# A change to a kernel

A Trainium2 kernel in raw Bass. Each change is traced through the code before it is run; then its result is given, and at the end why.

## The inputs

From the reference program:

~~~python
kernel_name = 'mk_xattn_ffn_d2_seqx_r4_88db03'
~~~

The reference program's inputs, by name, type and shape:

~~~text
x: float32 [8, 512, 256]
ctx_1024: float32 [8, 512, 256]
mask_BxS2_bf1: bool [8, 512]
L0_xattn_Wq: float32 [256, 256]
L0_xattn_bq: float32 [256]
L0_xattn_Wk: float32 [256, 256]
L0_xattn_bk: float32 [256]
L0_xattn_Wv: float32 [256, 256]
L0_xattn_bv: float32 [256]
L0_xattn_Wo: float32 [256, 256]
L0_xattn_bo: float32 [256]
L0_ffn_gate_w: float32 [16, 256]
L0_ffn_e_bias: float32 [16]
L0_ffn_gate_proj: float32 [16, 128, 256]
L0_ffn_up_proj: float32 [16, 128, 256]
L0_ffn_down_proj: float32 [16, 256, 128]
L0_ffn_shared_gate_w: float32 [128, 256]
L0_ffn_shared_up_w: float32 [128, 256]
L0_ffn_shared_down_w: float32 [256, 128]
L1_xattn_gm: float32 [256]
L1_xattn_bm: float32 [256]
L1_xattn_gl: float32 [256]
L1_xattn_bl: float32 [256]
L1_xattn_Wq: float32 [256, 1024]
L1_xattn_Wk: float32 [256, 1024]
L1_xattn_Wv: float32 [256, 1024]
L1_xattn_Wo: float32 [1024, 256]
L1_ffn_gate_w: float32 [8, 256]
L1_ffn_w_gate: float32 [8, 256, 352]
L1_ffn_w_up: float32 [8, 256, 352]
L1_ffn_w_down: float32 [8, 352, 256]
L1_ffn_sw_gate: float32 [256, 704]
L1_ffn_sw_up: float32 [256, 704]
L1_ffn_sw_down: float32 [704, 256]
~~~

## The kernel

This version passes the check below. Parts that the changes do not touch are left out, as marked.

~~~python
from contextlib import ExitStack
import concourse.bass as bass
from concourse import mybir
P = 128
B, S, D = 8, 512, 256
TPB = S // P
NT = B * TPB
DC = D // P
EPS = 1e-5
H0 = 16
HD0 = D // H0
STRIDE = 16
# ... lines 13 to 18 left out
H1, HD1 = 16, 64
INNER = H1 * HD1
KEYS = 2 * S
NKT = KEYS // P
SCALE1 = HD1 ** -0.5
NPAIR = H1 // 2
NQUAD = H1 // 4
# ... lines 26 to 37 left out
HI, LO = 0, 1
PASSES = [(LO, HI), (HI, LO), (HI, HI)]
# ... lines 40 to 42 left out
    def done(self, instruction, by=1):
# ... lines 44 to 49 left out
    def sb(name, shape, dt=F32):
        return ctx.enter_context(nc.sbuf_tensor(name, shape, dt))
# ... lines 52 to 65 left out
def ln_vector(dve, s, n, src, st, mv, ve, rs, dst):
# ... lines 67 to 78 left out
    for t in range(TPB):
        dve.tensor_scalar(dst(t), src(t), mv[:, t, 0:1], rs[:, t:t + 1], ALU.subtract,
                          ALU.mult).then_inc(s["xhat"], 1)
# ... lines 82 to 92 left out
def layer0_attention(nc, io, res, ident):
    with ExitStack() as ctx:
        sb, ps, sem = scope(nc, ctx)
        xT = sb("a_xT", [P, DC, B * S])
        cT = sb("a_cT", [P, DC, B * S])
        with ExitStack() as inner:
# ... lines 99 to 111 left out
            x_turned, c_turned, x_out, c_out = (sem1(f"a_{n}") for n in ("x_turned", "c_turned", "x_out", "c_out"))
            with nc.Block() as block:
# ... lines 114 to 139 left out
                def _(dve):
# ... lines 141 to 146 left out
                    def emit(b, i, k):
# ... lines 148 to 150 left out
                        dve.tensor_copy(xT[:, :, bass.ds(b * S, S)], px[k][:, :, :]).then_inc(x_out, 1)
# ... lines 152 to 154 left out
                def _(act):
                    for k in range(2):
                        act.copy(ahead[:, 2 + k:3 + k], ident[:, 0:1]).then_inc(c_out, 1)
                    def emit(b, i, k):
# ... lines 159 to 161 left out
                        act.copy(cT[:, :, bass.ds(b * S, S)], pc[k][:, :, :]).then_inc(c_out, 1)
# ... lines 163 to 183 left out
        with ExitStack() as inner:
            sb2, ps2, sem2 = scope(nc, inner)
            w = {n: sb2(f"a_w{n}", [P, DC, D]) for n in "qkvo"}
            bias = {n: sb2(f"a_b{n}", [P, DC]) for n in "qkv"}
            bqs = sb2("a_bqs", [P, DC])
            bo = sb2("a_bo", [P, D])
            own = sb2("a_own", [P, S // 2])
# ... lines 191 to 195 left out
            pr = sb2("a_pr", [P, 2, S])
# ... lines 197 to 199 left out
            PT = sb2("a_PT", [P, 4, S])
            OT = sb2("a_OT", [P, DC, S])
# ... lines 202 to 204 left out
            mrow = sb2("a_mrow", [B, KEYS], F32R)
# ... lines 206 to 208 left out
            pT = ps2("a_pT", [P, 2, S])
            (w_in, own_ready, bqs_ready, k_done, k_ready, v_done, v_ready, vk_turned, vk_ready, q_done, q_ready,
             s_done, max_ready, shifted, exp_ready, sum_ready, rcp_ready, probs_ready, p_turned, p_ready, pv_done,
             o_ready, y_done, y_added, biased) = (sem2("a_" + n) for n in (
# ... lines 213 to 220 stand in the diff
                @block.sync
                def _(sp):
                    for n in "qkvo":
                        sp.dma_start(w[n][:, :, :], io[f"w{n}0"]).then_inc(w_in, 16)
                    for n in "qkv":
                        sp.dma_start(bias[n][:, :], io[f"b{n}0"]).then_inc(w_in, 16)
# ... lines 227 to 232 stand in the diff
                    pool.wait_ge(own_ready, 1)
                    v = own[:, :].rearrange("p (h j) -> p h j", j=KPH)
                    pool.affine_select(out=v, in_=v, compare_op=ALU.is_ge, fill=0.0, base=0,
                                       pattern=[[-HD0, H0 // 2], [0, KPH]], channel_multiplier=1).then_inc(own_ready, 1)
# ... lines 237 to 240 left out
                    for b in range(B):
                        r = res[:, b * TPB:(b + 1) * TPB, :]
                        pool.tensor_tensor(r, r, bo[:, :].rearrange("p (o d) -> p o d", o=1).to_broadcast([P, TPB, D]),
                                           ALU.add).then_inc(biased, 1)
                    pool.dma_start(m8[:, :], io["mask"]).then_inc(m_in, 16)
                    pool.wait_ge(m_in, 16)
                    pool.memset(mrow[:, S:KEYS].bitcast(F32), 0.0).then_inc(m_ready, 1)
                    pool.tensor_scalar(mrow[:, 0:S].rearrange("b (h j) -> b j h", j=KPH),
                                       m8[:, :].rearrange("b (j h) -> b j h", h=STRIDE), -1.0, MASKED, ALU.add, ALU.mult
                                       ).then_inc(m_ready, 1)
                    pool.wait_ge(m_ready, 2)
                    pool.dma_start(io["mask_bias"], mrow[:, :].bitcast(F32)).then_inc(m_out, 16)
                    pool.wait_ge(wr_in, 48)
                    for q in range(NQUAD):
                        hi = wq[:, HI, :, :, :].rearrange("p w c n -> p (w c) n")
                        src = wr[:, :, :, q * 256:(q + 1) * 256].rearrange("p w c n -> p (w c) n")
                        if q:
                            pool.wait_ge(wq_out, 16 * q)
                        pool.tensor_copy(hi, src).then_inc(wq_hi, 1)
                        pool.wait_ge(wq_hi, q + 1)
                        pool.tensor_tensor(wq[:, LO, :, :, :].rearrange("p w c n -> p (w c) n"), src, hi.bitcast(F32),
                                           ALU.subtract).then_inc(wq_lo, 1)
                        pool.wait_ge(wq_lo, q + 1)
                        pool.dma_start(io["w_split"][q].rearrange("p a w c n -> p (a w c n)"),
                                       wq[:, :, :, :, :].rearrange("p a w c n -> p (a w c n)").bitcast(F32)
                                       ).then_inc(wq_out, 16)
                    pool.wait_ge(m_out, 16)
                    pool.wait_ge(wq_out, 16 * NQUAD)
                @block.tensor
                def _(pe):
# ... lines 271 to 297 left out
                    def scores(b, k, qt):
# ... lines 299 to 306 left out
                        last.then_inc(s_done, 1)
# ... lines 308 to 363 left out
                def _(dve):
# ... lines 365 to 370 left out
                    def keys_values(b, m, done, ready, n, out):
# ... lines 372 to 374 left out
                        for c in range(DC):
                            dve.scalar_tensor_tensor(out[:, c, :], pKV[:, m, c * 256:(c + 1) * 256],
                                                     bias[n][:, c:c + 1], own[:, :], ALU.add,
                                                     ALU.mult).then_inc(ready, 1)
                    def shift(b, qt):
                        n, k = TPB * b + qt + 1, qt % 2
                        dve.wait_ge(s_done, n)
                        dve.tensor_reduce(mx[:, k, :], heads(pS[:, k, :]), AX.X, ALU.max).then_inc(max_ready, 1)
                        dve.wait_ge(max_ready, n)
                        dve.tensor_tensor(heads(sc[:, k, :]), heads(pS[:, k, :]), each(mx[:, k, :]),
                                          ALU.subtract).then_inc(shifted, 1)
# ... lines 386 to 469 left out
def moe_routes(nc, io, res, ident, XH, Wt, tag, E, route, rows=None):
    with ExitStack() as ctx:
        sb, ps, sem = scope(nc, ctx)
# ... lines 473 to 475 left out
        st = sb(f"{tag}_st", [P, TPB, 6])
# ... lines 477 to 562 left out
def chosen(dve, c, v, E, top, beats, rank, sel):
    v3, r3 = (x.rearrange("p (g e) -> p g e", e=E) for x in (v, rank))
# ... lines 565 to 590 left out
    n = c.done(dve.tensor_tensor(Wt[:, :, 0:E], sel.rearrange("p (t e) -> p t e", e=E), over(tot, E, "last"),
                                 ALU.mult))
# ... lines 593 to 624 left out
        n = c.done(dve.tensor_tensor(g, g, over(gsel[:, :], PG0, "last"), ALU.mult))
# ... lines 626 to 640 left out
def moe_experts(nc, io, res, ident, XH, Wt, tag, NX, F, source=None, skip=0, column=0, beside=Nothing()):
# ... lines 642 to 649 left out
    with ExitStack() as ctx:
        sb, ps, sem = scope(nc, ctx)
# ... lines 652 to 685 left out
        with nc.Block() as block:
# ... lines 687 to 752 left out
            def _(act):
                def split(e, j):
                    act.wait_ge(d_done, e * UPE - UPE + AHEAD if not isinstance(e, int) or e > 1 else AHEAD)
                    act.wait_ge(raw_gu_in, 16 * (e + 1))
                    for m, (out, raw) in enumerate(pieces(j)):
                        if m == 1:
                            act.wait_ge(raw_d_in, 16 * nsplit * (e + 1))
                        act.copy(out[:, HI, :], raw).then_inc(w_hi, 1)
# ... lines 761 to 775 left out
            def _(pool):
                for k in range(AHEAD):
                    pool.memset(ahead[:, k:k + 1], 0.0).then_inc(lo_done, 1)
                def split(e, j):
                    for m, (out, raw) in enumerate(pieces(j)):
                        pool.wait_ge(w_hi, NW * e + m + 1)
                        pool.tensor_tensor(out[:, LO, :], raw, out[:, HI, :].bitcast(F32), ALU.subtract
                                           ).then_inc(w_lo, 1)
# ... lines 784 to 797 left out
            def _(dve):
# ... lines 799 to 802 left out
                def mult(e, j, u):
# ... lines 804 to 829 left out
        sb, ps, sem = scope(nc, ctx)
# ... lines 831 to 834 left out
def route1(nc, io, sb, sem, pl, Wt, logits_done, tag, picked, slots_dram):
# ... lines 836 to 840 left out
    shifted, exp_done, steps = (sem(f"{tag}_{n}") for n in ("shifted", "exp_done", "steps"))
# ... lines 842 to 858 left out
        dve.tensor_tensor(by_token, pl[:, :, :], over(tot[:, :], E1, "last"), ALU.subtract).then_inc(shifted, 1)
# ... lines 860 to 864 left out
        n = c.done(dve.tensor_tensor(by_token, by_token, over(tot[:, :], E1, "last"), ALU.mult))
# ... lines 866 to 878 left out
def layer1_plan(nc, picked, Wt, slot, wk, bexp):
    TE = NT * E1
    with ExitStack() as ctx:
        sb, ps, sem = scope(nc, ctx)
# ... lines 883 to 897 left out
        with nc.Block() as block:
# ... lines 899 to 912 left out
            def _(dve):
# ... lines 914 to 925 left out
                step(dve.tensor_tensor(more, over(total, NT, "last"), over(thr[:, :], E1, "ahead"), ALU.is_gt))
# ... lines 927 to 939 left out
                n_ = prefix(dve, c, cnt, cnt2, E1, lambda a, i, j: v3(a)[:, :, i:j])
# ... lines 941 to 950 left out
        self.rows, self.slot, self.xslots, self.sent = rows, slot, xslots, 0
# ... lines 952 to 965 left out
        self.res, self.slot, self.wk, self.yslots = res, slot, wk, yslots
# ... lines 967 to 1006 left out
def layer1_blocks(nc, io, ident, bexp, xslots, yslots):
    with ExitStack() as ctx:
        sb, ps, sem = scope(nc, ctx)
# ... lines 1010 to 1039 left out
        with nc.Block() as block:
# ... lines 1041 to 1106 left out
            def _(act):
# ... lines 1108 to 1116 left out
                def emit(j, i, k):
# ... lines 1118 to 1124 left out
                    if within(j, 2, NBLK + 1):
# ... lines 1126 to 1128 left out
                        act.copy(y[:, k, :], pY[:, :]).then_inc(y_ready, 1)
                for_blocks(act, emit)
            @block.vector
            def _(dve):
                def emit(j, i, k):
                    if within(j, 0, NBLK - 1):
# ... lines 1135 to 1137 left out
                        dve.tensor_tensor(h[:, k, :], sg[:, k, :], pU[k][:, :], ALU.mult).then_inc(h_ready, 1)
# ... lines 1139 to 1146 left out
def layer1_ffn(nc, io, res, ident):
    xslots = nc.dram_tensor("x_slots", (NBLK * P, D), F32, kind="Internal").ap()
    yslots = nc.dram_tensor("y_slots", (NBLK * P, D), F32, kind="Internal").ap()
    with ExitStack() as ctx:
        sb, ps, sem = scope(nc, ctx)
        Wt = sb("m1_Wt", [P, NT, E1 + NS1])
        XH = sb("m1_XH", [P, 2, DC, B * S], F32R)
        slot = sb("m1_slot", [P, TOPK1, NT], mybir.dt.uint32)
        wk = sb("m1_wk", [P, TOPK1, NT])
        bexp = sb("m1_bexp", [P, NBLK], mybir.dt.int32)
        with ExitStack() as inner:
# ... lines 1158 to 1163 left out
            moe_experts(nc, io, res, ident, XH, Wt, "ea", 1, F1, "e1", 0, E1, Dispatch(sem1, rows, slot, xslots))
        layer1_blocks(nc, io, ident, bexp, xslots, yslots)
        moe_experts(nc, io, res, ident, XH, Wt, "eb", 1, F1, "e1", 1, E1 + 1,
                    Combine(sb, sem, res, slot, wk, yslots, io["out"]))
def layer1_keys_in(nc, io, res, ident, kv):
    with ExitStack() as ctx:
        sb, ps, sem = scope(nc, ctx)
        cin = sb("c_cin", [P, 2, TPB, D])
        xh = sb("c_xh", [P, 2, 2, TPB, D])
        st = sb("c_st", [P, 2, TPB, 6])
# ... lines 1174 to 1184 left out
        with nc.Block() as block:
# ... lines 1186 to 1207 left out
            def _(pool):
                def emit(b, i, k):
                    for m in range(2):
                        pool.wait_ge(y_hi, 2 * b + m + 1)
                        pool.tensor_tensor(ys[:, k, m, LO, :, :], yf[:, k, m, :, :],
                                           ys[:, k, m, HI, :, :].bitcast(F32), ALU.subtract).then_inc(y_lo, 1)
                for_batches(pool, emit)
            @block.scalar
            def _(act):
# ... lines 1217 to 1219 left out
                def emit(b, i, k):
# ... lines 1221 to 1227 left out
                    for m in range(2):
                        act.wait_ge(turned, 2 * b + m + 1)
                        for c in range(DC):
                            act.activation(yf[:, k, m, c, :], px[k][m][:, c, :], ACT.Identity,
                                           bias=gb[:, m, 1, c:c + 1], scale=gb[:, m, 0, c:c + 1]).then_inc(y_done, 1)
                        act.wait_ge(y_done, DC * (2 * b + m + 1))
                        act.copy(ys[:, k, m, HI, :, :], yf[:, k, m, :, :]).then_inc(y_hi, 1)
                for_batches(act, emit)
            @block.vector
            def _(dve):
                def normalise(b, i, k):
# ... lines 1239 to 1259 left out
                    for m in range(2):
                        for t in range(TPB):
                            dve.tensor_scalar(xh[:, k, m, t, :], src[m](t), mv[:, m, t, 0:1], rs[:, m, t:t + 1],
                                              ALU.subtract, ALU.mult).then_inc(xhat, 1)
# ... lines 1264 to 1270 left out
            def _(pe):
                def emit(b, i, k):
# ... lines 1273 to 1275 left out
                    for m in range(2):
                        for t in range(TPB):
                            for c in range(DC):
                                last = pe.transpose(px[k][m][:, c, t * P:(t + 1) * P],
                                                    xh[:, k, m, t, c * P:(c + 1) * P], ident[:, :])
# ... lines 1281 to 1290 stand in the diff
class Step:
    def __init__(self, g, parity, by2, b=None, batch_half=None, off=None):
        self.g, self.parity, self.by2, self.b, self.batch_half, self.off = g, parity, by2, b, batch_half, off
NSTEP = B * NPAIR
def split(u):
    kind = u.rstrip("0123456789")
    return kind, int(u[len(kind):] or 0)
def present(kind, st):
    if not isinstance(st.g, int):
# ... lines 1300 to 1306 stand in the diff
    return st.g < NSTEP
PROLOGUE = "Q KK VV0 VV1 S0 S1 S2 S3 S4 S5 S6 S7 N".split()
def order(st):
    units = PROLOGUE if isinstance(st.g, int) and st.g == -1 else WHOLE[st.parity]
    return [split(u) for u in units if present(split(u)[0], st)]
def slot_of(st, unit):
    units = [split(u) for u in (PROLOGUE if isinstance(st.g, int) and st.g == -1 else WHOLE[st.parity])]
    return [u for u in units if u[0] in SLOTTED].index(unit) % SLOTS
def step_before(st):
    if isinstance(st.g, int) and st.g <= 1:
        return {-1: None, 0: Step(-1, 1, None), 1: Step(0, 0, 0, 0, 0, 0)}[st.g]
    return Step(st.g - 1, 1 - st.parity, st.by2 if st.parity else st.by2 - 1)
# ... lines 1319 to 1322 left out
    earlier = [(st, u) for u in reversed(here[:here.index(unit)])]
# ... lines 1324 to 1334 left out
def use(st, kind):
    if isinstance(st.g, int) and st.g == -1:
        before = 0
    elif isinstance(st.g, int) and st.g == 0:
        before = 1
    elif isinstance(st.g, int) and st.g == NSTEP:
        before = 3 * NSTEP - 1
    else:
        before = 3 * st.g
    return before + bank_uses(st).index(kind) + 1
def for_steps(eng, emit, unroll_halves=False):
    emit(Step(-1, 1, None))
    emit(Step(0, 0, 0, 0, 0, 0))
    def four(b, h):
        for off in range(1, 5):
            emit(Step(8 * b + 4 * h + off, off % 2, 4 * b + 2 * h + off // 2, b, h, off))
# ... lines 1351 to 1354 left out
        else:
            with eng.Fori(0, 2) as h:
                four(b, h)
    four(B - 1, 0)
# ... lines 1359 to 1370 stand in the diff
        biased = sb("d_biased", [P, 2, S])
        turn = sb("d_turn", [P, 2])
        V = [sb(f"d_V{k}", [P, NKT, 256]) for k in range(2)]
        pr = sb("d_pr", [P, NKT, 2, S])
# ... lines 1375 to 1402 stand in the diff
            return slots[slot_of(st, (kind, n))]
        def values_before(st):
            return 0 if isinstance(st.g, int) and st.g == -1 else 2 * st.by2 + 2
        def pair(st):
            if isinstance(st.g, int) and st.g == -1:
                return 0, 0, 0
            return (st.parity + 1) % 2, st.g + 1, st.by2 + (1 if st.parity else 0)
        with nc.Block() as block:
            @block.sync
# ... lines 1412 to 1425 stand in the diff
                    if "KK" in (kind for kind, _ in order(st)):
                        if first or st.off == 0:
                            bb = 0
                        elif st.batch_half == 1 and st.off >= 3:
# ... lines 1430 to 1440 stand in the diff
                                     ).partition_broadcast(P)).then_inc(mask_in[j], 16)
                    for what, _ in order(st):
                        if what == "KK" and not first and not st.parity:
                            sp.wait_ge(kk_done, gp + 1)
                            sp.wait_ge(bank_done, use(st, "Q"))
                            if st.off:
                                k = 1 if st.off == 2 else 0
                                nq = (2 * st.batch_half + (3 if st.off == 2 else 4)) % NQUAD
                                if not (isinstance(st.g, int) and st.g >= NSTEP - 4):
                                    sp.dma_start(W[k][:, :, :, :, :].bitcast(F32), wsp[nq]).then_inc(w_in[k], 16)
                                if st.batch_half == 1 and st.off == 2 and not isinstance(st.b, int):
                                    sp.dma_start(kv[:, :, :, :].bitcast(F32), kv_d[bass.ds(st.b + 1, 1)].rearrange(
                                        "b p a c n -> (b p) a c n")).then_inc(kv_in, 16)
                            else:
                                sp.dma_start(W[0][:, :, :, :, :].bitcast(F32), wsp[2]).then_inc(w_in[0], 16)
                for_steps(sp, emit, unroll_halves=True)
            @block.tensor
            def _(pe):
                pe.wait_ge(set_up, SET_UP)
                def emit(st):
                    first = isinstance(st.g, int) and st.g == -1
                    j, gp, by2 = pair(st)
                    T = None if first else NKT * st.g
                    q = st.parity
                    def bank(kind):
                        n = use(st, kind)
                        if not (isinstance(n, int) and n == 1):
                            pe.wait_ge(bank_read, n - 1)
                    def slot_free(kind, n=0):
                        for s, (k_, m) in slot_before(st, (kind, n)):
                            if k_ == "ST":
                                pe.wait_ge(exp_done, NKT * s.g + m + 1)
                            elif k_ == "S":
                                pe.wait_ge(max_done, MAXES * pair(s)[1] + maxes_before(m + 1))
                            elif k_ == "KK":
                                pe.wait_ge(k_lo, pair(s)[1] + 1)
                            elif k_ == "VV":
                                pe.wait_ge(v_read, values_before(s) + m + 1)
# ... lines 1479 to 1492 left out
                    def outputs(par, s, tt, vb):
                        pe.wait_ge(exp_done, tt + 1)
# ... lines 1495 to 1502 left out
                    for what, n in order(st):
                        if not first and st.off in (1, 3) and what == first_use and n == 0:
                            pe.wait_ge(w_in[wk], 16 * (2 * st.b + st.batch_half) + (16 if st.off == 1 else 32))
                            if st.off == 3:
                                pe.wait_ge(kv_in, 16 * (st.b + st.batch_half + 1))
                        if what == "KK":
# ... lines 1509 to 1511 left out
                            last.then_inc(kk_done, 1)
                        elif what == "Q":
                            bank(what)
                            if first:
                                pe.wait_ge(kv_in, 16)
                                pe.wait_ge(w_in[0], 16)
                            project(pm[:, :], 2, 1).then_inc(bank_done, 1)
                        elif what == "VV":
                            out = slot_free(what, n)
                            for t in range(4):
                                kt = 4 * n + t
                                for c in range(DC):
                                    for m, (xp, wp) in enumerate(PASSES):
                                        last = pe.matmul(out[:, t // 2, (t % 2) * 256:(t % 2 + 1) * 256],
                                                         kv[:, xp, c, kt * P:(kt + 1) * P], W[wk][:, wp, 1, c, :],
                                                         start=(c == 0 and m == 0),
                                                         stop=(c == DC - 1 and m == len(PASSES) - 1))
                            last.then_inc(v_done, 1)
                        elif what == "S":
                            m, qt = n // TPB, n % TPB
                            if n == 0:
                                pe.wait_ge(q_hi, gp + 1)
                                pe.wait_ge(k_hi, gp + 1)
                            out = slot_free(what, n)
                            for h in range(2):
                                last = pe.matmul(out[:, h, :], QH[j][own[h], qt * P:(qt + 1) * P],
# ... lines 1538 to 1546 stand in the diff
                                last = pe.matmul(pm[:, qt * P:(qt + 1) * P], nm[:, q, qt, :], identr[:, :], start=True,
                                                 stop=True)
                            last.then_inc(bank_done, 1)
                        elif what == "ST":
# ... lines 1551 to 1563 stand in the diff
                            if n == 0:
                                pe.wait_ge(o_copied, st.g + 1)
                            outputs(q, n, T + n, vb_now)
                        elif what == "den":
                            bank(what)
                            pe.wait_ge(acc_done, 7 * st.g + 7)
                            for h in range(2):
                                last = pe.matmul(pm[own[h], :], ones[:, :], acc[:, 1 - q, h, :],
# ... lines 1572 to 1595 stand in the diff
                            act.copy(KH[j][:, :].rearrange("p (a n) -> p a n", a=2), slot(st, what)[:, :, :]
                                     ).then_inc(k_hi, 1)
                        elif what == "Q":
                            act.wait_ge(bank_done, use(st, what))
                            if not (isinstance(st.g, int) and st.g <= 0):
                                act.wait_ge(st_done, NKT * st.g)
                            act.mul(QH[j][:, :], pm[:, :], SCALE1).then_inc(q_hi, 1)
                        elif what == "VV":
                            vb = 0 if first else {1: 1, 3: 0}[st.off]
                            act.wait_ge(v_done, values_before(st) + n + 1)
                            if not first:
                                act.wait_ge(pv_done, NKT * st.g + PT)
                            act.copy(V[vb][:, 4 * n:4 * n + 4, :].rearrange("p (a t) n -> p a (t n)", a=2),
                                     slot(st, what, n)[:, :, :]).then_inc(v_read, 1)
                        elif what == "M":
                            act.wait_ge(bank_done, use(st, what))
                            act.copy(QM[:, :], pm[:, :]).then_inc(bank_read, 1)
                        elif what == "den":
                            act.wait_ge(bank_done, use(st, what))
                            act.wait_ge(ot_done, st.g + 1)
# ... lines 1616 to 1626 stand in the diff
                            act.copy(osb[:, q, :], pO[:, :]).then_inc(o_copied, 1)
                for_steps(act, emit)
            @block.vector
            def _(dve):
# ... lines 1631 to 1641 stand in the diff
                                              ALU.subtract).then_inc(k_lo, 1)
                        elif what == "Q":
                            dve.wait_ge(q_hi, gp + 1)
                            dve.scalar_tensor_tensor(QL[j][:, :], pm[:, :], SCALE1, QH[j][:, :].bitcast(F32), ALU.mult,
                                                     ALU.subtract).then_inc(bank_read, 1)
                        elif what == "S":
                            m, qt = n // TPB, n % TPB
# ... lines 1649 to 1655 stand in the diff
                                        dve.wait_ge(max_done, MAXES * gp + 2 * n + h - 1)
                                    elif not (isinstance(gp, int) and gp == 0):
                                        dve.wait_ge(max_done, MAXES * gp)
                                    dve.memset(turn[:, h:h + 1], 0.0)
                                    dve.tensor_tensor_reduce(biased[:, h, :], out[:, h, :], masked[j][:, :], -1.0,
                                                             MASKED, ALU.add, ALU.min,
                                                             nm2[:, j, h * TPB + qt, m:m + 1]).then_inc(max_done, 1)
                            else:
# ... lines 1664 to 1669 stand in the diff
                            dve.tensor_tensor(columns, halves[:, :, :, 0], halves[:, :, :, 1], ALU.min
                                              ).then_inc(max_done, 1)
                        elif what == "r":
                            if n == 0:
                                dve.wait_ge(bank_read, use(st, "den"))
                            quarter = slice(n * P, (n + 1) * P)
                            dve.reciprocal(rb[:, quarter], rb[:, quarter]).then_inc(r_done, 1)
# ... lines 1677 to 1683 stand in the diff
                            r = res[:, bass.ds(TPB * st.b, TPB), :].rearrange("p (a t) d -> p a (t d)", a=2)
                            dve.tensor_tensor(r, r, slot(st, what)[:, :, :], ALU.add).then_inc(y_added, 1)
# ... lines 1686 to 1699 stand in the diff
                    if isinstance(st.g, int) and st.g in (-1, NSTEP):
                        return
                    q = st.parity
                    for s in range(1, NKT):
                        T = NKT * st.g + s
                        pool.wait_ge(exp_done, T + 1)
                        if s == 1:
                            if not (isinstance(st.g, int) and st.g < 2):
                                pool.wait_ge(bank_done, use(step_before(st), "den"))
                            a = pr[:, 0, :, :]
                        else:
                            pool.wait_ge(acc_done, 7 * st.g + s - 1 + 7)
                            a = acc[:, q, :, :]
                        pool.tensor_tensor(acc[:, q, :, :], a, pr[:, s % PT, :, :], ALU.add).then_inc(acc_done, 1)
                for_steps(pool, emit)
# ... lines 1715 to 1727 stand in the diff
            def _(pool):
                pool.memset(ident[:, :], 0.0).then_inc(id_ready, 1)
                pool.wait_ge(id_ready, 1)
                pool.affine_select(out=ident[:, :], in_=ident[:, :], compare_op=ALU.not_equal, fill=1.0, base=0,
                                   pattern=[[-1, P]], channel_multiplier=1).then_inc(id_ready, 1)
        io["out"] = out
        io["w_split"] = nc.dram_tensor("w_split", (NQUAD, P, 2, 3, DC, 256), F32, kind="Internal").ap()
        io["mask_bias"] = nc.dram_tensor("mask_bias", (B, KEYS), F32, kind="Internal").ap()
        for phase in PHASES:
            phase(nc, io, res, ident)
# ... lines 1738 to 1745 left out
def _widths(w):
    return w.reshape(D, NS1, F1).transpose(1, 2, 0)
# ... lines 1748 to 1772 left out
def kernel(**inputs):
# ... lines 1774 to 1778 left out
    arrays, io = {}, {}
    for name, a in laid_out(_np, {k: _np.asarray(v) for k, v in inputs.items()}).items():
        arrays[f"in_{name}_dram"] = a
        io[name] = nc.dram_tensor(f"in_{name}_dram", a.shape, _mybir.dt.from_np(a.dtype), kind="ExternalInput").ap()
# ... lines 1783 to 1786 left out
~~~

## The check

Each version is built for the chip and then run in the instruction-level simulator with its race detector on. The run must end, and the outputs must be finite and agree with the reference within bounds. A version can fail by a data race, a semaphore race, a deadlock, NaN or inf, wrong values, a read of memory that it has not written, or a refusal by the build. The simulator fills memory that was never written with NaN and refuses most reads of bytes that still belong to an earlier tile.

## Change 1, to the kernel above

~~~diff
--- before.py
+++ after.py
@@ -213,8 +213,8 @@
                  "w_in own_ready bqs_ready k_done k_ready v_done v_ready vk_turned vk_ready q_done q_ready s_done "
                  "max_ready shifted exp_ready sum_ready rcp_ready probs_ready p_turned p_ready pv_done o_ready "
                  "y_done y_added biased").split())
-            wr_in, m_in, m_ready, wq_hi, wq_lo, wq_out, m_out = (sem2("a_" + n) for n in (
-                "wr_in m_in m_ready wq_hi wq_lo wq_out m_out").split())
+            wr_in, m_in, m_ready, wq_hi, wq_lo, wq_out, m_out, col_in = (sem2("a_" + n) for n in (
+                "wr_in m_in m_ready wq_hi wq_lo wq_out m_out col_in").split())
             def known(b, *values):
                 return isinstance(b, int) and b in values
             with nc.Block() as block:
@@ -227,6 +227,10 @@
                     sp.dma_start(bo[:, :], io["bo0"].partition_broadcast(P)).then_inc(w_in, 16)
                     for m, n in enumerate("kvq"):
                         sp.dma_start(wr[:, m, :, :], io[f"w{n}1"]).then_inc(wr_in, 16)
+                    sp.wait_ge(m_out, 16)
+                    sp.dma_start(io["mask_col"][:, :], io["mask_bias"].rearrange("b (s p) -> p (b s)", p=P),
+                                 allow_slow_non_contiguous=True).then_inc(col_in, 16)
+                    sp.wait_ge(col_in, 16)
                 @block.gpsimd
                 def _(pool):
                     pool.memset(own[:, :], 1.0).then_inc(own_ready, 1)
@@ -1281,10 +1285,10 @@
                         last.then_inc(turned, 1)
                 for_batches(pe, emit)
 WHOLE = (
-    """M KK Q ST0 ST1 ST2 S0 S1 PV0 PV1 S2 ST3 S3 den PV2 PV3 S4 ST4 r0 ST5 r1 r2 ST6 ST7 S5 PV4 r3 PV5 PV6 PV7 O
-       S6 S7 YY N""".split(),
-    """Q KK M VV0 den S0 ST0 ST1 S1 ST2 ST3 ST4 ST5 ST6 r0 ST7 r1 r2 S2 r3 PV0 PV1 PV2 PV3 S3 S4 S5 PV4 PV5 PV6 PV7
-       S6 S7 VV1 N O YY""".split())
+    """M KK Q ST0 ST1 ST2 S0 S1 PV0 PV1 S2 ST3 S3 den PV2 PV3 r0 S4 ST4 r1 ST5 r2 r3 ST6 ST7 oh S5 ol PV4 PV5
+       PV6 PV7 O S6 S7 YY N""".split(),
+    """Q KK M VV0 den S0 ST0 ST1 S1 ST2 ST3 ST4 ST5 ST6 r0 ST7 r1 r2 S2 r3 PV0 PV1 PV2 PV3 oh S3 ol S4 S5 PV4 PV5
+       PV6 PV7 S6 S7 VV1 N O YY""".split())
 BANK = ("M", "Q", "den")
 SLOTS = 3
 SLOTTED = ("ST", "S", "KK", "VV", "YY")
@@ -1300,7 +1304,7 @@
         return True
     if st.g == -1:
         return kind in ("Q", "KK", "VV", "S", "N")
-    if kind in ("den", "r", "YY"):
+    if kind in ("den", "r", "oh", "ol", "YY"):
         return st.g > 0
     if kind in ("Q", "KK", "VV", "S", "N"):
         return st.g < NSTEP - 1
@@ -1359,12 +1363,13 @@
     for off in range(1, 4):
         emit(Step(NSTEP - 4 + off, off % 2, NSTEP // 2 - 2 + off // 2, B - 1, 1, off))
     emit(Step(NSTEP, 0, NSTEP // 2, B - 1, 1, 4))
-def layer1_pairs(nc, io, res, ident, kv_d, wsp, mb):
+def layer1_pairs(nc, io, res, ident, kv_d, wsp, mb, mask_col):
     with ExitStack() as ctx:
         sb, ps, sem = scope(nc, ctx)
         kv = sb("d_kv", [P, 2, DC, KEYS], F32R)
         W = [sb(f"d_W{k}", [P, 2, 3, DC, 256], F32R) for k in range(2)]
-        KH, KL, KM = ([sb(f"d_{n}{j}", [P, KEYS], F32R) for j in range(2)] for n in ("KH", "KL", "KM"))
+        KH, KL = ([sb(f"d_{n}{j}", [P, KEYS], F32R) for j in range(2)] for n in ("KH", "KL"))
+        first_row = sb("d_first_row", [P, P], F32R)
         QH, QL = ([sb(f"d_{n}{j}", [P, S], F32R) for j in range(2)] for n in ("QH", "QL"))
         QM = sb("d_QM", [P, S], F32R)
         masked = [sb(f"d_masked{j}", [P, S]) for j in range(2)]
@@ -1375,28 +1380,29 @@
         acc = sb("d_acc", [P, 2, 2, S])
         osb = sb("d_osb", [P, 2, S])
         rb = sb("d_rb", [P, S])
-        OT = sb("d_OT", [P, 2, S])
-        Wo = sb("d_Wo", [P, NPAIR, D])
+        OT = sb("d_OT", [P, S])
+        OS = sb("d_OS", [P, 2, S], F32R)
+        Wo = sb("d_Wo", [P, NPAIR, 2, D], F32R)
         nm2 = sb("d_nm2", [P, 2, 8, 2])
         nm = sb("d_nm", [P, 2, TPB, P], F32R)
         identr = sb("d_identr", [P, P], F32R)
         ones = sb("d_ones", [P, HD1])
-        onerow = sb("d_onerow", [1, KEYS], F32R)
+        key_bias = sb("d_key_bias", [P, 2, NKT])
         ahead = sb("d_ahead", [P, 8])
         slots = [ps(f"d_p{k}", [P, 2, S]) for k in range(SLOTS)]
         pO = ps("d_pO", [P, S])
         pm = ps("d_pm", [P, S])
-        (set_up, set_rows, wo_in, kv_in, bank_done, bank_read, kk_done, k_hi, k_lo, q_hi, v_done, v_read, s_done,
+        (set_up, wo_in, wo_hi, wo_lo, bias_ready, ot_hi, ot_lo, kv_in, bank_done, bank_read, kk_done, k_hi, k_lo, q_hi, v_done, v_read, s_done,
          max_done, st_done, exp_done, pv_done, acc_done, o_copied, ot_done, r_done, y_done, y_added) = (
              sem("d_" + n) for n in (
-                 "set_up set_rows wo_in kv_in bank_done bank_read kk_done k_hi k_lo q_hi v_done v_read s_done "
+                 "set_up wo_in wo_hi wo_lo bias_ready ot_hi ot_lo kv_in bank_done bank_read kk_done k_hi k_lo q_hi v_done v_read s_done "
                  "max_done st_done exp_done pv_done acc_done o_copied ot_done r_done y_done y_added").split())
         w_in = [sem(f"d_w_in{k}") for k in range(2)]
         mask_in = [sem(f"d_mask_in{k}") for k in range(2)]
         own = (slice(0, HD1), slice(HD1, P))
         PT = NKT
         MAXES = 3 * TPB + 1
-        SET_UP = 8
+        SET_UP = 6
         def maxes_before(n):
             return 2 * n if n <= TPB else TPB + n
         def slot(st, kind, n=0):
@@ -1412,14 +1418,8 @@
             def _(sp):
                 sp.dma_start(kv[:, :, :, :].bitcast(F32), kv_d[0]).then_inc(kv_in, 16)
                 sp.dma_start(W[0][:, :, :, :, :].bitcast(F32), wsp[0]).then_inc(w_in[0], 16)
-                sp.wait_ge(set_up, SET_UP)
-                for j in range(2):
-                    for h in range(2):
-                        sp.dma_start(KM[j][h * HD1:h * HD1 + 1, :].bitcast(F32), onerow[:, :].bitcast(F32)
-                                     ).then_inc(set_rows, 16)
-                sp.wait_ge(set_rows, 4 * 16)
+                sp.dma_start(V[1][:, :, :], io["wo1"]).then_inc(wo_in, 16)
                 sp.dma_start(W[1][:, :, :, :, :].bitcast(F32), wsp[1]).then_inc(w_in[1], 16)
-                sp.dma_start(Wo[:, :, :], io["wo1"]).then_inc(wo_in, 16)
                 def emit(st):
                     j, gp, by2 = pair(st)
                     first = isinstance(st.g, int) and st.g == -1
@@ -1430,11 +1430,6 @@
                             bb = st.b + 1
                         else:
                             bb = st.b
-                        if not first and not (isinstance(st.g, int) and st.g == 0):
-                            sp.wait_ge(st_done, NKT * st.g)
-                        for h in range(2):
-                            sp.dma_start(KM[j][h * HD1 + 1:h * HD1 + 2, :].bitcast(F32),
-                                         mb[bass.ds(bb, 1), :]).then_inc(mask_in[j], 16)
                         if not first and not (isinstance(st.g, int) and st.g == 0):
                             sp.wait_ge(max_done, MAXES * st.g)
                         sp.dma_start(masked[j][:, :], mb[bass.ds(bb, 1), 0:S].rearrange("o n -> (o n)"
@@ -1538,9 +1533,6 @@
                                                  KH[j][own[h], m * S:(m + 1) * S], start=True, stop=True)
                             last.then_inc(s_done, 1)
                         elif what == "M":
-                            if isinstance(st.g, int) and st.g == 0:
-                                pe.wait_ge(wo_in, 16)
-                                pe.wait_ge(set_rows, 4 * 16)
                             bank(what)
                             pe.wait_ge(max_done, MAXES * st.g + MAXES)
                             for qt in range(TPB):
@@ -1551,13 +1543,14 @@
                             s = n
                             if s == 0:
                                 pe.wait_ge(bank_read, use(st, "M"))
-                                pe.wait_ge(mask_in[q], 48 * st.by2 + 48)
                                 pe.wait_ge(k_lo, st.g + 1)
                             out = slot_free(what, n)
-                            terms = [(KM[q], QM), (KL[q], QH[q]), (KH[q], QL[q]), (KH[q], QH[q])]
+                            keys = slice(s * P, (s + 1) * P)
+                            terms = [(first_row[:, :], QM), (KL[q][:, keys], QH[q]), (KH[q][:, keys], QL[q]),
+                                     (KH[q][:, keys], QH[q])]
                             for i, (k_, q_) in enumerate(terms):
                                 for h in range(2):
-                                    last = pe.matmul(out[:, h, :], k_[own[h], s * P:(s + 1) * P],
+                                    last = pe.matmul(out[:, h, :], k_[own[h], :],
                                                      q_[own[h], :], start=(i == 0), stop=(i == len(terms) - 1))
                             last.then_inc(st_done, 1)
                         elif what == "PV":
@@ -1572,24 +1565,35 @@
                                                  start=True, stop=True, skip_group_check=True)
                             last.then_inc(bank_done, 1)
                         elif what == "YY":
-                            pe.wait_ge(ot_done, st.g + 2)
+                            if isinstance(st.g, int) and st.g == 1:
+                                pe.wait_ge(wo_lo, 1)
+                            pe.wait_ge(ot_lo, st.g)
                             out = slot_free(what)
-                            wo = Wo[:, bass.ds(4 * st.batch_half + st.off - 1, 1), :].rearrange("p a d -> p (a d)")
+                            wo = Wo[:, bass.ds(4 * st.batch_half + st.off - 1, 1), :, :].rearrange(
+                                "p a w d -> p (a w) d")
                             for t in range(TPB):
-                                last = pe.matmul(out[:, t // 2, (t % 2) * D:(t % 2 + 1) * D],
-                                                 OT[:, 1 - q, t * P:(t + 1) * P], wo, start=True, stop=True)
+                                for n_, (op, wp) in enumerate(PASSES):
+                                    last = pe.matmul(out[:, t // 2, (t % 2) * D:(t % 2 + 1) * D],
+                                                     OS[:, op, t * P:(t + 1) * P], wo[:, wp, :],
+                                                     start=(n_ == 0), stop=(n_ == len(PASSES) - 1))
                             last.then_inc(y_done, 1)
                 for_steps(pe, emit)
             @block.scalar
             def _(act):
                 act.copy(ahead[:, 2:3], ident[:, 0:1]).then_inc(o_copied, 1)
                 act.copy(identr[:, :], ident[:, :]).then_inc(set_up, 1)
+                act.wait_ge(wo_in, 16)
+                act.copy(Wo[:, :, HI, :], V[1][:, :, :]).then_inc(wo_hi, 1)
+                act.wait_ge(wo_lo, 1)
                 def emit(st):
                     first = isinstance(st.g, int) and st.g == -1
                     j, gp, by2 = pair(st)
                     q = st.parity
                     for what, n in order(st):
-                        if what == "KK":
+                        if what == "oh":
+                            act.wait_ge(ot_done, st.g + 2)
+                            act.copy(OS[:, HI, :], OT[:, :]).then_inc(ot_hi, 1)
+                        elif what == "KK":
                             act.wait_ge(kk_done, gp + 1)
                             if not (isinstance(st.g, int) and st.g <= 0):
                                 act.wait_ge(st_done, NKT * st.g)
@@ -1616,11 +1620,13 @@
                             act.copy(rb[:, :], pm[:, :]).then_inc(bank_read, 1)
                         elif what == "ST":
                             T = NKT * st.g + n
+                            if n == 0:
+                                act.wait_ge(bias_ready, st.g + 1)
                             act.wait_ge(st_done, T + 1)
                             act.wait_ge(pv_done, T + 1)
                             act.wait_ge(acc_done, 7 * st.g + max(n, 1))
-                            act.activation(pr[:, n % PT, :, :], slot(st, what, n)[:, :, :], ACT.Exp
-                                           ).then_inc(exp_done, 1)
+                            act.activation(pr[:, n % PT, :, :], slot(st, what, n)[:, :, :], ACT.Exp,
+                                           bias=key_bias[:, q, n:n + 1]).then_inc(exp_done, 1)
                         elif what == "O":
                             act.wait_ge(pv_done, NKT * st.g + NKT + PT)
                             act.wait_ge(ot_done, st.g + 1)
@@ -1631,11 +1637,19 @@
                 for k in range(2):
                     dve.memset(ahead[:, 3 + k:4 + k], 0.0).then_inc(ot_done, 1)
                 dve.memset(ahead[:, 5:6], 0.0).then_inc(y_added, 1)
+                dve.wait_ge(wo_hi, 1)
+                dve.tensor_tensor(Wo[:, :, LO, :], V[1][:, :, :], Wo[:, :, HI, :].bitcast(F32),
+                                  ALU.subtract).then_inc(wo_lo, 1)
                 def emit(st):
                     j, gp, by2 = pair(st)
+                    first = isinstance(st.g, int) and st.g == -1
                     q = st.parity
                     for what, n in order(st):
-                        if what == "KK":
+                        if what == "ol":
+                            dve.wait_ge(ot_hi, st.g)
+                            dve.tensor_tensor(OS[:, LO, :], OT[:, :], OS[:, HI, :].bitcast(F32), ALU.subtract
+                                              ).then_inc(ot_lo, 1)
+                        elif what == "KK":
                             dve.wait_ge(k_hi, gp + 1)
                             dve.tensor_tensor(KL[j][:, :].rearrange("p (a n) -> p a n", a=2), slot(st, what)[:, :, :],
                                               KH[j][:, :].rearrange("p (a n) -> p a n", a=2).bitcast(F32),
@@ -1649,7 +1663,7 @@
                             out = slot(st, what, n)
                             dve.wait_ge(s_done, NKT * gp + n + 1)
                             if n == 0:
-                                dve.wait_ge(mask_in[j], 48 * by2 + 48)
+                                dve.wait_ge(mask_in[j], 16 * by2 + 16)
                             if m == 0:
                                 for h in range(2):
                                     if n:
@@ -1664,6 +1678,12 @@
                                 both = nm2[:, j, :, m].rearrange("p (o t) -> p o t", o=2)[:, :, qt]
                                 dve.tensor_reduce(both, out[:, :, :], AX.X, ALU.max, negate=True).then_inc(max_done, 1)
                         elif what == "N":
+                            if first or st.off == 0:
+                                bb = 0
+                            else:
+                                bb = st.b + st.batch_half if st.off >= 3 else st.b
+                            dve.tensor_copy(key_bias[:, j, :], mask_col[:, bass.ds(NKT * bb, NKT)]
+                                            ).then_inc(bias_ready, 1)
                             dve.wait_ge(max_done, MAXES * gp + MAXES - 1)
                             halves = nm2[:, j, :, :].rearrange("p (o t) m -> p o t m", o=2)
                             columns = nm[:, j, :, :].rearrange("p t (o c) -> p o t c", c=HD1)[:, :, :, 0]
@@ -1677,7 +1697,7 @@
                             if n == TPB - 1:
                                 dve.wait_ge(r_done, TPB * st.g)
                                 dve.wait_ge(o_copied, st.g + 1)
-                                dve.tensor_tensor(OT[:, 1 - q, :], osb[:, 1 - q, :], rb[:, :], ALU.mult
+                                dve.tensor_tensor(OT[:, :], osb[:, 1 - q, :], rb[:, :], ALU.mult
                                                   ).then_inc(ot_done, 1)
                         elif what == "YY":
                             dve.wait_ge(y_done, st.g)
@@ -1686,14 +1706,12 @@
                 for_steps(dve, emit)
             @block.gpsimd
             def _(pool):
-                for j in range(2):
-                    pool.memset(KM[j][:, :].bitcast(F32), 0.0).then_inc(set_up, 1)
-                pool.memset(onerow[:, :].bitcast(F32), 1.0).then_inc(set_up, 1)
+                pool.memset(first_row[:, :].bitcast(F32), 0.0).then_inc(set_up, 1)
                 pool.memset(nm[:, :, :, :].bitcast(F32), 0.0).then_inc(set_up, 1)
                 pool.memset(ones[:, :], 1.0).then_inc(set_up, 1)
-                pool.wait_ge(set_up, SET_UP - 2)
-                for c in (1, HD1 + 1):
-                    pool.memset(nm[:, :, :, c:c + 1].bitcast(F32), 1.0).then_inc(set_up, 1)
+                pool.wait_ge(set_up, 4)
+                for c in (0, HD1):
+                    pool.memset(first_row[c:c + 1, :].bitcast(F32), 1.0).then_inc(set_up, 1)
                 pool.memset(ahead[:, 6:7], 0.0).then_inc(pv_done, PT)
                 pool.memset(ahead[:, 7:8], 0.0).then_inc(acc_done, 7)
                 def emit(st):
@@ -1715,13 +1733,14 @@
 def layer1_attention(nc, io, res, ident):
     kv = nc.dram_tensor("kv_split", (B, P, 2, DC, KEYS), F32, kind="Internal").ap()
     layer1_keys_in(nc, io, res, ident, kv)
-    layer1_pairs(nc, io, res, ident, kv, io["w_split"], io["mask_bias"])
+    layer1_pairs(nc, io, res, ident, kv, io["w_split"], io["mask_bias"], io["mask_col"])
 PHASES = [layer0_attention, layer0_ffn, layer1_attention, layer1_ffn]
 def network(nc, io, out):
     with ExitStack() as ctx:
         sb, ps, sem = scope(nc, ctx)
         res = sb("res", [P, NT, D])
         ident = sb("ident", [P, P])
+        io["mask_col"] = sb("mask_col", [P, B * NKT])
         id_ready = sem("id_ready")
         with nc.Block() as block:
             @block.gpsimd
~~~

### Trace

1. Hunks in order.
- Layer 0: new semaphore `col_in`; SP waits `m_out`, DMAs DRAM `mask_bias` into SBUF `mask_col` [128, 64].
- `WHOLE`: units `oh`, `ol` added, `r` units moved; `present` gates them on `st.g > 0`.
- Buffers: `KM`, `onerow` go; `first_row`, `OS`, `key_bias` come; `OT` loses its parity axis; `Wo` gains HI/LO as F32R; `SET_UP` 8 to 6; `set_rows` goes; `wo_hi wo_lo bias_ready ot_hi ot_lo` come.
- SP: `wo1` is loaded into `V[1]`; the `KM` DMAs and their `st_done` wait go.
- PE: `M` loses `wo_in`, `set_rows`; `ST` loses `mask_in`, uses `first_row`; `YY` makes three passes over `OS`, `Wo`.
- ACT: `Wo` HI copy, `oh`, Exp with `bias=key_bias`.
- DVE: `Wo` LO, `ol`, `mask_in` 48 to 16, `key_bias` copy in `N`, single `OT`.
- Pool: `first_row` set-up. `mask_col` allocated in `network`.

2. `mask_col`. Is `mask_bias` complete when read? `sp.wait_ge(m_out, 16)` follows the pool DMA's full increment, which the Trainium skill (DMA: Bandwidth & Descriptors) states as all data landed. With KEYS = 1024, `(b s)` gives 8·8 = 64 = `B * NKT` columns; element-wise descriptors number 8192, 512 per engine, far under 65,535. `sp.wait_ge(col_in, 16)` ends the write inside layer 0.

3. `set_up`. Increments: ACT `identr` 1, pool three memsets 3, two row memsets 2, total 6 = `SET_UP`. `pool.wait_ge(set_up, 4)` stands before the last two, so 4 needs all of the first four. The row memsets start at partitions 0 and 64. `pe.wait_ge(set_up, SET_UP)` covers every reader.

4. `V[1]` as staging. Shape [128, 8, 256] equals `Wo[:, :, HI, :]`. Chain: `wo_in` 16, ACT copy, `wo_hi` 1, DVE subtract, `wo_lo` 1, `act.wait_ge(wo_lo, 1)` before any `VV` copy on ACT. PE's first `YY`, at g = 1, waits `ot_lo`, which DVE's `ol` raises after its `wo_lo` subtract. DVE's `wait_ge(wo_hi, 1)` depends only on the DMA and ACT's preamble, so no cycle forms.

5. Arithmetic of `ST`. The term `first_row[own[h], :]` by `QM[own[h], :]` picks row h·64 of `QM`, the negated maximum, as the old ones row of `KM` did. The mask moves to a per-partition bias: partitions of `out` are keys `s*128 + p`, matching `mask_col[p, 8b + s]`, shared by both heads. Batch index in `N`: step g fills slot j = (parity+1)%2 for pair g+1; g = 7 (b 0, half 1, off 3) gives bb 1 for pair 8; g = 3 (half 0, off 3) gives 0; g = 60 gives 7, columns 56..63. In range.

6. `mask_in`. One DMA of 16 per step with `KK` remains on `mask_in[j]`. Prologue: j 0, by2 0, wait 16. g = 0: j 1, by2 0, wait 16. g = 1: j 0, by2 1, wait 32. These match; `sp.wait_ge(max_done, MAXES * st.g)` still separates successive DMAs.

7. `bias_ready`. `N` runs at g = -1..62; after step g the count is g+2. ACT's `ST0` of step g waits g+1, the copy of step g-1 into slot q. The read after write is closed.

8. Can `N` of step g overwrite `key_bias[:, j, :]` while the Exps of step g-1 read it? Slot j is the parity of g-1. The copy stands before `N`'s own wait, so earlier DVE waits must carry it. For g ≥ 1, `r3` waits `o_copied >= g+1`, the `O` copy of step g-1, which waited `pv_done` for that step's eight PVs, each behind `exp_done`. `r3` precedes `N` in both orders. At g = 0 slot 1 has no earlier reader; the prologue writes slot 0.

9. `OT` single buffer. `ot_done` starts at 2; `r3` of step g makes it g+2, which `oh` waits for; `ot_hi` becomes g, `ol` waits g; `ot_lo` becomes g, `YY` waits g. Does `r3` of g+1 overwrite `OT` under `oh(g)` or `ol(g)`? `r0(g+1)` waits `bank_read` for `den(g+1)`. PE issues `den(g+1)` after `YY(g)`, which waited `ot_lo >= g`, and `ol` waited `ot_hi`. `YY` is in step g, `den` in the next, so the chain holds both readers.

10. `OS` single buffer. `oh(g+1)` overwrites HI read by `YY(g)` matmuls; it carries no `y_done` wait. It waits `ot_done >= g+3`, from DVE `r3(g+1)`, issued after `dve.wait_ge(y_done, st.g)` in DVE's `YY(g)`. `ol(g+1)` sits on DVE behind that same wait. Both are closed by that line.

11. Deadlock, parity 0 (g = 2). ACT order: `M KK Q ST0..ST3 den ST4..ST7 oh O`. `oh` needs `r3(2)`: `bank_read` of `den` (ACT, earlier), `o_copied >= 3` (step 1's `O`), and DVE's earlier `S0..S4`, which PE issues before `ST4` and which on PE need only `q_hi`, `k_hi` and slots freed by earlier units; DVE's `S0` also waits `mask_in`. DVE then runs `S5`, `ol`, `S6`, `S7`, `YY`, `N`. `S5` on PE waits for a slot held by an Exp or max earlier than `oh`. PE's `S6`, `S7` need the Exps of `ST6`, `ST7`, ahead of `oh`. `oh`, `ol` are not in `SLOTTED`, and the slotted order is unchanged. No cycle.

12. Parity 1 (g = 1). ACT: `Q KK M VV0 den ST0..ST7 oh VV1 O`. DVE: `Q KK S0 S1 r0 r1 r2 S2 r3 S3 ol S4..S7 N YY`. `r3(1)` needs `o_copied >= 2`, from `O(0)`; `S2` on PE follows `ST7`, whose slot was freed by an Exp before `oh`. `ol` needs `oh`, which needs the Exps (PE `ST`, earlier) and `r3`. PE's `S4` waits on the Exp of `ST7`, `S5` and `S6` on the maxes of `S2` and `S3`, all before `ol`, and `ol` needs nothing from PE past `S3`. `ST0(g)` on ACT waits `N(g-1)`, behind DVE `YY(g-1)` in parity 0, which needs PE's `YY(g-1)`, all in the previous step. Last step g = 64: `den r oh ol YY` only; waits 66, 64, 64 are reached.

13. Removed waits. `st_done` on SP guarded only `KM`. `mask_in` on PE guarded only `KM`. `wo_in` is now waited for on ACT, and PE's `YY` stands behind `wo_lo` through `ot_lo`.

14. `YY` accumulation. Each t opens a group with `start` at n_ = 0 and closes after three passes before the next t shares the bank; the Trainium skill (PSUM — Partial Sum Buffer) states that the clear touches bits, not data. `wo[:, wp, :]` keeps the register offset on the moving operand; `OS` and `Wo` are both F32R, produced by ACT copy and DVE subtract.

15. Space per partition. Freed: `KM` 8192, `onerow` 4096, `OT` 2048, total 14336. Added: `first_row` 512, `OS` 4096, `Wo` 8192, `key_bias` 64, `mask_col` 256, total 13120. Layer 1 pairs shrinks by 1216 bytes. Other phases grow by 256; their totals cannot be formed. Semaphores grow by four here, one in layer 0.

16. Weighing. No printed line yields a certain fault. The riskiest new access is ACT's `oh` write to `OS[:, HI, :]`, closed through `dve.wait_ge(y_done, st.g)` and `ot_done`; next is the `key_bias` overwrite, closed by `dve.wait_ge(o_copied, st.g + 1)`. Residual risk lies in the builder's handling of the element-wise DMA and the 256 bytes. The forecast is a pass.

Verdict before the run: it passes the check (chance of passing: 72 in 100).

### Result

The version failed with a data race.

~~~text
RaceCondition: Serialization hazard (Pool instruction with Q7 core 0 writing SBUF partitions 64-79 then Pool instruction with Q7 core 4 writing SBUF partitions 64-79): the earlier instruction is Pool instruction #278 and engine Pool is only synchronized with Pool instructions through #276 when the current instruction issues; two Q7 cores both reading, or both writing, the same 16 SBUF partitions at the same time can corrupt data and hang the Pool engine (seen on trn2 hardware). Make the Pool engine wait for the earlier instruction's completion before it issues the current one.
Earlier instruction:
I-9864 :  PL Memset out=[dt.float32@d_first_row_set+8192:[[128, 1], [1, 128]]] mode=Const constant=1065353216  update:S[d_set_up]++1
Current instruction:
I-9865 :  PL Memset out=[dt.float32@d_ahead_set+6:[[8, 128], [1, 1]]] mode=Const constant=0  update:S[d_pv_done]+=8
~~~

## Trying a fix

The message names two Pool memsets. The earlier, #278, is `pool.memset(first_row[c:c + 1, :]...)` at c = `HD1` = 64. Q7 cores are counted from the operand's start partition, so core 0 writes in partitions 64-79. The current one, `ahead[:, 6:7]`, starts at partition 0 and gives 64-79 to core 4. `pool.wait_ge(set_up, 4)` stands before both row memsets and reaches only #276, the third full memset, so nothing keeps core 4 behind core 0. Change 1 set this off by replacing the `nm` column memsets, which began at partition 0, with rows at 0 and 64; step 3 counted `set_up` but not cores. The repair must wait for #278 between the loop and `ahead[:, 6:7]`. A wait on the full `SET_UP` does so. No other printed Pool compute output starts off partition 0.

~~~diff
--- before.py
+++ after.py
@@ -1713,4 +1713,5 @@
                 for c in (0, HD1):
                     pool.memset(first_row[c:c + 1, :].bitcast(F32), 1.0).then_inc(set_up, 1)
+                pool.wait_ge(set_up, SET_UP)
                 pool.memset(ahead[:, 6:7], 0.0).then_inc(pv_done, PT)
                 pool.memset(ahead[:, 7:8], 0.0).then_inc(acc_done, 7)
~~~

`set_up` reaches 6 only with ACT's `identr` copy and all five Pool memsets, so #278 is complete before core 4 starts. ACT's copy waits on nothing from Pool, so the wait cannot deadlock, and no memory or semaphore is added. The two row memsets both run on core 0 and need no wait between them. The remaining risk is a second fault in the new `OS`, `key_bias` or `YY` code that this early failure hid; steps 7 to 12 hold on the printed waits. Chance of passing: 82 in 100.

The patched version passed the check.

The run confirms that the wait orders the row memset at partition 64 before `ahead[:, 6:7]`: the patch cures the fault and keeps the whole change. The patched version was not run on a chip. The new wait adds no dependence on ACT: the earlier `pool.wait_ge(set_up, 4)` already needs ACT's `identr` copy. What it adds for both `ahead` memsets is the completion of the two row memsets, and since each adds 1 to a count of 4, only the count of 6 shows that both are done.

## Why change 1 failed

The deciding rule comes from the message: two Q7 cores must not both write, or both read, the same 16 partitions at once. Here it fires across different tensors. Before the change, the `ahead` memset followed `nm` column memsets that spanned all 128 partitions from partition 0, so each core met only its own partitions. The Trainium skill (GPSIMD Engine Reference) states that consecutive Pool instructions are no barrier between cores.

The trace in hindsight. Step 3 went wrong by omission. Its counts are right (1 + 3 + 2 = 6), and it recorded that the row memsets start at partitions 0 and 64, but it checked only that the earlier set-up writes finish before them, and the PE readers. It never visited the next Pool instruction or asked whether Pool writes to different tensors need ordering.

The diff showed the change of shape: full-height `nm[:, :, :, c:c + 1]` memsets became one-partition writes, the second starting at 64, with a 128-partition write next and no wait between. That is enough under the message's rule.

Step 16, "No printed line yields a certain fault", is therefore false. The sums of step 15 recount correctly. The trace named no second fault, and the patched version passes with its `OS` and `key_bias` orderings unchanged.

To carry over. When a change leaves two GpSimd compute instructions whose operands start at different partitions, count the cores from each start. If different cores would both read, or both write, the same 16 partitions, in any tensors, check that a wait on the earlier instruction's completion, or an explicit drain, stands between them on Pool.
